# Weight and input prologue restaged: six gate/up slots, a separate w_down buffer, first-group x preloaded, permute work re-dealt between engines

A Trainium2 kernel in raw Bass, reviewed for correctness before it was run.

## The reference

~~~python
import numpy as np
import jax
import jax.numpy as jnp
def _softmax(x, axis=-1):
    return jax.nn.softmax(x, axis=axis)
def _gelu(x):
    return jax.nn.gelu(x, approximate=True)
def _silu(x):
    return jax.nn.silu(x)
def _sigmoid(x):
    return jax.nn.sigmoid(x)
def _layernorm(x, axis=-1, eps=1e-05):
    m = jnp.mean(x, axis=axis, keepdims=True)
    v = jnp.var(x, axis=axis, keepdims=True)
    return (x - m) / jnp.sqrt(v + eps)
def _scatter_add(tgt, idx, src, axis=0):
    return tgt.at[idx].add(src)
def _segment_sum(src, seg, n):
    return jax.ops.segment_sum(src, seg, n)
kernel_name = 'mk_adaln_ffn_d1_seqx_r8_fa4d2c'
def setup_inputs(seed: int=0):
    np.random.seed(seed)
    _w = jnp.asarray
    def _rec_inputs():
        import jax
        import jax.numpy as jnp
        _rk = jax.random.key(seed)
        x = -0.000125 + 0.9999 * jax.random.normal(jax.random.fold_in(_rk, 1), (128, 32, 512), jnp.float32)
        _lenS = 32 - jax.random.randint(jax.random.fold_in(_rk, 7), (128,), 0, max(1, 32 // 4) + 1, jnp.int32)
        _lenS2 = 32 - jax.random.randint(jax.random.fold_in(_rk, 8), (128,), 0, max(1, 32 // 4) + 1, jnp.int32)
        cond_128 = 0.0061147 + 1.02565 * jax.random.normal(jax.random.fold_in(_rk, 11), (128, 128), jnp.float32)
        fside_S_0 = -0.022604 + 0.987366 * jax.random.normal(jax.random.fold_in(_rk, 12), (32,), jnp.float32)
        return (x, cond_128, fside_S_0)
    x, cond_128, fside_S_0 = _rec_inputs()
    def _L0_cond_setup():
        import jax, jax.numpy as jnp
        import numpy as np
        from jax import lax
        N, C_IN, L = (32, 32, 512)
        C_OUT, K, GROUPS = (32, 9, 4)
        C_DIM, PAD, STRIDE = (128, 4, 1)
        key = jax.random.key(seed)
        k1, k2, k3, k4, k5 = jax.random.split(key, 5)
        x = jax.random.normal(k1, (N, C_IN, L), dtype=jnp.float32)
        c = jax.random.normal(k2, (N, C_DIM), dtype=jnp.float32)
        weight = jax.random.normal(k3, (C_OUT, C_IN // GROUPS, K), dtype=jnp.float32)
        c_weight = jax.random.normal(k4, (C_OUT, C_DIM), dtype=jnp.float32)
        bias = jax.random.normal(k5, (C_OUT,), dtype=jnp.float32)
        return {'x': x, 'c': c, 'weight': weight, 'c_weight': c_weight, 'bias': bias}
    _L0_cond_all = _L0_cond_setup()
    _L0_cond_in = {k: v for k, v in _L0_cond_all.items() if k in ('weight', 'c_weight')}
    del _L0_cond_all
    def _L0_ffn_setup():
        import jax, jax.numpy as jnp
        import numpy as np
        D = 512
        F = 1376
        B, S = (4, 256)
        key = jax.random.key(seed)
        k_x, k_g, k_u, k_d = jax.random.split(key, 4)
        scale = 0.02
        return {'x': jax.random.normal(k_x, (B, S, D), dtype=jnp.float32), 'W_gate': jax.random.normal(k_g, (F, D), dtype=jnp.float32) * scale, 'W_up': jax.random.normal(k_u, (F, D), dtype=jnp.float32) * scale, 'W_down': jax.random.normal(k_d, (D, F), dtype=jnp.float32) * scale}
    _L0_ffn_all = _L0_ffn_setup()
    _L0_ffn_in = {k: v for k, v in _L0_ffn_all.items() if k in ('W_gate', 'W_up', 'W_down')}
    del _L0_ffn_all
    return {'x': x, 'cond_128': cond_128, 'fside_S_0': fside_S_0, 'L0_cond_weight': _L0_cond_in['weight'], 'L0_cond_c_weight': _L0_cond_in['c_weight'], 'L0_ffn_W_gate': _L0_ffn_in['W_gate'], 'L0_ffn_W_up': _L0_ffn_in['W_up'], 'L0_ffn_W_down': _L0_ffn_in['W_down']}
def reference(x, cond_128, fside_S_0, L0_cond_weight, L0_cond_c_weight, L0_ffn_W_gate, L0_ffn_W_up, L0_ffn_W_down):
    import jax
    import jax.numpy as jnp
    def _L0_cond_ref(x, c, weight, c_weight, bias):
        import jax, jax.numpy as jnp
        import numpy as np
        from jax import lax
        N, C_IN, L = (32, 32, 512)
        C_OUT, K, GROUPS = (32, 9, 4)
        C_DIM, PAD, STRIDE = (128, 4, 1)
        out = lax.conv_general_dilated(x, weight, window_strides=(STRIDE,), padding=[(PAD, PAD)], dimension_numbers=('NCH', 'OIH', 'NCH'), feature_group_count=GROUPS)
        ctx = jnp.einsum('nd,od->no', c, c_weight)
        out = out + ctx[:, :, None] + bias[None, :, None]
        return out
    def _L0_ffn_ref(x, W_gate, W_up, W_down):
        import jax, jax.numpy as jnp
        import numpy as np
        D = 512
        F = 1376
        B, S = (4, 256)
        out_shape = x.shape[:-1] + (W_down.shape[0],)
        xt = x.reshape(-1, x.shape[-1])
        up = xt @ W_up.T
        gate = jax.nn.silu(xt @ W_gate.T)
        y = gate * up @ W_down.T
        return y.reshape(out_shape)
    x = x + _L0_ffn_ref(_L0_cond_ref(x, cond_128, L0_cond_weight, L0_cond_c_weight, fside_S_0), L0_ffn_W_gate, L0_ffn_W_up, L0_ffn_W_down)
    return x
_drawn_inputs = setup_inputs
def setup_inputs(seed=0):
    import zlib
    import numpy as np
    out = dict(_drawn_inputs(seed))
    spreads = {}
    factors = {}
    for name, (base, spread) in spreads.items():
        noise = np.random.default_rng([zlib.crc32(name.encode()), seed]).standard_normal(out[name].shape)
        drawn = base * np.exp(spread * noise) if base else spread * noise
        out[name] = jnp.asarray(drawn.astype(out[name].dtype))
    for name, factor in factors.items():
        out[name] = (out[name] * factor).astype(out[name].dtype)
    return out
~~~

## The kernel before

This version passed the check below.

~~~python
from contextlib import ExitStack
import concourse.bass as bass
from concourse import mybir
F32 = mybir.dt.float32
F32R = mybir.dt.float32r
BF16 = mybir.dt.bfloat16
ALU = mybir.AluOpType
ACT = mybir.ActivationFunctionType
P = 128
def adaln_ffn(nc, x, cond, bias, conv_w, ctx_w, w_gate, w_up, w_down, out):
    N, CH, L = x.shape
    _, CG, TAPS = conv_w.shape
    F = w_gate.shape[0]
    G = CH // CG
    PAD = TAPS // 2
    R = P // CG
    KC = L // P
    JJ = P // R
    WB = 4
    STEPS = L // R // WB
    TOK = WB * P
    OB = TOK // N
    FC = -(-F // P)
    HEAD_P = R - PAD
    HEAD0 = HEAD_P * CG
    HALO = TAPS - 1
    QN = HALO + R
    TB0 = (R - HALO) * CG
    ROW = L + PAD
    assert N == P and CG == 8 and R == 16 and KC == 4 and QN % 2 == 0 and CH * CG * TAPS == conv_w.shape[0] * conv_w.shape[1] * conv_w.shape[2]
    def width(fc):
        return min(P, F - fc * P)
    GU_LOADS = -(-FC // 2)
    LOADS = 2 * GU_LOADS + KC
    GU_UNITS = 2 * FC
    D_PARTS = -(-FC // 4)
    UNITS = GU_UNITS + KC * D_PARTS
    UNITS_PER_STEP = 3
    NAT = max(2 * ROW, F)
    NSLOT = 3
    NPERM = 3
    PERM_AHEAD = 2
    def unit_load(u):
        if u < GU_UNITS:
            return (u // FC) * GU_LOADS + (u % FC) // 2
        return 2 * GU_LOADS + (u - GU_UNITS) // D_PARTS
    def last_unit(load):
        return max(u for u in range(UNITS) if unit_load(u) == load)
    def permuter(u):
        return ("ACT", "ACT", "ACT", "POOL")[u % 4]
    def permuted(u):
        return sum(permuter(v) == permuter(u) for v in range(u + 1))
    def units_of(k):
        return range(UNITS_PER_STEP * k, min(UNITS_PER_STEP * (k + 1), UNITS))
    with ExitStack() as ctx:
        def sb(name, shape, dt=F32, stack=ctx):
            return stack.enter_context(nc.sbuf_tensor(name, shape, dt))
        def ps(name, shape):
            return ctx.enter_context(nc.psum_tensor(name, shape, F32))
        def sem(name):
            return ctx.enter_context(nc.semaphore(name))
        wgu_hi = sb("wgu_hi", [P, KC, 2, F], F32R)
        wgu_lo = sb("wgu_lo", [P, KC, 2, F], F32R)
        wd_hi = sb("wd_hi", [P, FC, L], F32R)
        wd_lo = sb("wd_lo", [P, FC, L], F32R)
        with ExitStack() as early:
            w_nat = sb("w_nat", [P, NSLOT, NAT], F32, early)
            w_perm = sb("w_perm", [P, NPERM, L], F32, early)
        h_hi = sb("h_hi", [P, KC, TOK], F32R)
        h_lo = sb("h_lo", [P, KC, TOK], F32R)
        g_hi = sb("g_hi", [P, 2, TOK], F32R)
        g_lo = sb("g_lo", [P, 2, TOK], F32R)
        stage = sb("stage", [P, 2, KC, TOK])
        x_in = sb("x_in", [P, CG, P])
        x_blk = sb("x_blk", [P, WB, R, CG])
        xt_hi = sb("xt_hi", [P, (2 * WB + 1) * P], F32R)
        xt_lo = sb("xt_lo", [P, (2 * WB + 1) * P], F32R)
        win = sb("win", [P, JJ, P])
        head = sb("head", [P, P])
        act_f = sb("act_f", [P, TOK])
        res = sb("res", [P, OB, L])
        ctxb = sb("ctxb", [P, G, P])
        toep = sb("toep", [P, G, QN, CG])
        ta_hi = sb("ta_hi", [P, P], F32R)
        ta_lo = sb("ta_lo", [P, P], F32R)
        tb_hi = sb("tb_hi", [P, P], F32R)
        tb_lo = sb("tb_lo", [P, P], F32R)
        ident = sb("ident", [P, P])
        ctx_w_rep = res[:, 0, :].rearrange("d (g p o) -> d g p o", g=G, p=R)
        cond_nat = res[:, 1, 0:P]
        cond_t = res[:, 1, P:2 * P]
        ctx_w_nat = res[0:CH, 1, 256:384]
        conv_w_t = res[0:CG * TAPS, 1, 384:384 + 3 * CH // 2].bitcast(BF16).rearrange("k (a o) -> k a o", a=3)
        conv_w_nat = res[0:CH, 1, 432:432 + CG * TAPS]
        conv_w_rest = res[0:CG * TAPS, 2, 160:160 + 2 * CH].rearrange("k (a o) -> k a o", a=2)
        SEL_W = QN + R - 1
        select = res[0:CG * TAPS, 2, 0:CG * SEL_W // 2].bitcast(BF16).rearrange("k (s c) -> k s c", c=CG)
        bias_nat = res[0:1, 2, 320:320 + CH]
        ones = res[0:1, 2, 352:352 + P]
        bias_rep = res[0:1, 3, :].rearrange("d (g p o) -> d g p o", g=G, p=R)
        acc = ps("acc", [P, OB, L])
        gate_ps = ps("gate_ps", [P, TOK])
        up_ps = ps("up_ps", [P, TOK])
        xt_ps = ps("xt_ps", [P, WB * P])
        conv_ps = ps("conv_ps", [P, WB * P])
        small_in = sem("small_in")
        consts = sem("consts")
        setup_t = sem("setup_t")
        parts = sem("parts")
        setup_c = sem("setup_c")
        setup_mm = sem("setup_mm")
        setup_done = sem("setup_done")
        w_loaded = [sem(f"w_loaded{i}") for i in range(NSLOT)]
        w_wrapped = sem("w_wrapped")
        w_permuted = {e: sem(f"w_permuted_{e}") for e in ("ACT", "POOL")}
        w_turned = sem("w_turned")
        w_hi_done = sem("w_hi_done")
        acc_free = sem("acc_free")
        x_loaded = sem("x_loaded")
        blocking = sem("blocking")
        x_blocked = sem("x_blocked")
        x_turned = sem("x_turned")
        xt_hi_done = sem("xt_hi_done")
        xt_lo_done = sem("xt_lo_done")
        t_hi_done = sem("t_hi_done")
        t_lo_done = sem("t_lo_done")
        conv_done = sem("conv_done")
        conv_out = sem("conv_out")
        staged = [sem(f"staged{i}") for i in range(KC)]
        h_hi_done = sem("h_hi_done")
        h_lo_done = sem("h_lo_done")
        h_read = sem("h_read")
        gate_done = sem("gate_done")
        sig_done = sem("sig_done")
        silu_done = sem("silu_done")
        up_done = sem("up_done")
        g_done = sem("g_done")
        g_hi_done = sem("g_hi_done")
        g_lo_done = sem("g_lo_done")
        g_read = sem("g_read")
        y_done = sem("y_done")
        res_loaded = [sem(f"res_loaded{i}") for i in range(OB)]
        y_stored = [sem(f"y_stored{i}") for i in range(OB)]
        def weight_views(u, wgu, wd):
            bank = acc[:, u % OB, :].rearrange("p (i f) -> p i f", f=P)
            if u < GU_UNITS:
                which, fc = u // FC, u % FC
                w = width(fc)
                return [(wgu[:, :, which, fc * P:fc * P + w], bank[:, :, 0:w])]
            dq, part = (u - GU_UNITS) // D_PARTS, (u - GU_UNITS) % D_PARTS
            f0, f1 = 4 * part, min(4 * part + 4, F // P)
            views = [(wd[:, f0:f1, dq * P:(dq + 1) * P], bank[:, 0:f1 - f0, :])]
            if part == D_PARTS - 1 and F % P:
                views.append((wd[0:F % P, f1, dq * P:(dq + 1) * P], bank[0:F % P, f1 - f0, :]))
            return views
        CPG = STEPS + 1
        LD = 16
        def split3(hi_w, lo_w, hi_x, lo_x):
            return ((hi_w, hi_x), (lo_w, hi_x), (hi_w, lo_x))
        def copy_block(eng, k):
            r0 = (k % 2) * WB * R
            eng.tensor_copy(x_blk[:], x_in[:, :, r0:r0 + WB * R].rearrange("n c (b r) -> n b r c", r=R)
                            ).then_inc(x_blocked, 1)
        def load_x(eng, grp, i):
            eng.dma_start(x_in[:], x[:, bass.ds(grp * CG, CG), i * P:(i + 1) * P]).then_inc(x_loaded, LD)
        def permute_w(eng, copy, u):
            n, w, at = unit_load(u), width(u % FC), (u % FC) % 2 * ROW + PAD
            eng.wait_ge(w_wrapped, n + 1)
            if u >= NPERM:
                eng.wait_ge(w_turned, u - NPERM + 1)
            copy(w_perm[0:w, u % NPERM, :].rearrange("f (i p j) -> f i p j", i=KC, p=R),
                 w_nat[0:w, n % NSLOT, at:at + L].rearrange("f (i j p) -> f i p j", i=KC, p=R)
                 ).then_inc(w_permuted[permuter(u)], 1)
        def load_w(eng, n):
            if n >= NSLOT:
                eng.wait_ge(w_turned, last_unit(n - NSLOT) + 1)
            slot = w_nat[:, n % NSLOT, :]
            if n < 2 * GU_LOADS:
                w, j = (w_gate, w_up)[n // GU_LOADS], n % GU_LOADS
                rows = min(2 * P, F - 2 * P * j)
                if rows == 2 * P:
                    dst = slot[:, 0:2 * ROW].rearrange("p (c l) -> p c l", c=2)[:, :, 0:L]
                    src = w[2 * P * j:2 * P * j + rows, :].rearrange("(c p) l -> p c l", p=P)
                else:
                    dst, src = slot[0:rows, 0:L], w[2 * P * j:2 * P * j + rows, :]
            else:
                dq = n - 2 * GU_LOADS
                dst, src = slot[:, 0:F], w_down[dq * P:(dq + 1) * P, :]
            eng.dma_start(dst, src).then_inc(w_loaded[n % NSLOT], LD)
        def windows(grp, i):
            if isinstance(grp, int) and i in (1, 2):
                return res[:, 2 * i - 2:2 * i, :].rearrange("p a (w n) -> p (a w) n", n=P)
            return win
        block = ctx.enter_context(nc.Block())
        @block.sync
        def _(sp):
            def stage_chunk(grp, i):
                sp.wait_ge(conv_out, CPG * grp + 2 * i + 3)
                for o in range(CG):
                    sp.dma_start(stage[:, o // OB, i, (o % OB) * P:(o % OB + 1) * P],
                                 windows(grp, i)[o:P:CG, :, :]).then_inc(staged[i], LD)
            def load_res(blk):
                for tt in range(OB):
                    sp.dma_start(res[:, tt, :], x[:, bass.ds(blk * OB + tt, 1), :]).then_inc(res_loaded[tt], LD)
            def store_y(blk, last=False):
                for tt in range(OB):
                    sp.wait_ge(acc_free, UNITS + OB * blk + tt + 1)
                    sp.dma_start(out[:, bass.ds(blk * OB + tt, 1), :], res[:, tt, :]).then_inc(y_stored[tt], LD)
                for tt in range(OB):
                    sp.wait_ge(y_stored[tt], LD * (blk + 1))
                if not last:
                    load_res(blk + 1)
            sp.dma_start(conv_w_nat, conv_w.rearrange("o c k -> o (c k)")).then_inc(small_in, LD)
            sp.dma_start(ctx_w_nat, ctx_w).then_inc(small_in, LD)
            sp.dma_start(cond_nat, cond).then_inc(small_in, LD)
            sp.dma_start(bias_nat, bias.rearrange("(a o) -> a o", a=1)).then_inc(small_in, LD)
            load_x(sp, 0, 0)
            for n in range(NSLOT):
                load_w(sp, n)
            for i in range(KC):
                stage_chunk(0, i)
            for i in (1, 2):
                sp.wait_ge(staged[i], LD * CG)
            load_res(0)
            def iteration(g, conv):
                if conv:
                    sp.wait_ge(x_blocked, STEPS * (g + 1))
                    load_x(sp, g + 1, 0)
                store_y(2 * g)
                if conv:
                    for i in range(KC):
                        if i < KC - 1:
                            sp.wait_ge(x_blocked, STEPS * (g + 1) + 2 * i + 2)
                            load_x(sp, g + 1, i + 1)
                        if i == 0:
                            sp.wait_ge(h_lo_done, 2 * KC * (g + 1))
                        stage_chunk(g + 1, i)
                store_y(2 * g + 1, last=not conv)
            with sp.Fori(0, G - 1) as g:
                iteration(g, True)
            iteration(G - 1, False)
        @block.gpsimd
        def _(pool):
            pool.memset(ident[:], 0.0).then_inc(consts, 1)
            pool.memset(res[0:CG * TAPS, 2, 0:CG * SEL_W // 2], 0.0).then_inc(consts, 1)
            pool.memset(ones, 1.0).then_inc(consts, 1)
            pool.memset(tb_hi[:, 0:TB0].bitcast(F32), 0.0).then_inc(consts, 1)
            pool.memset(tb_lo[:, 0:TB0].bitcast(F32), 0.0).then_inc(consts, 1)
            pool.wait_ge(consts, 5)
            pool.affine_select(out=ident[:], in_=ident[:], compare_op=ALU.not_equal, fill=1.0, base=0,
                               pattern=[[-1, P]], channel_multiplier=1).then_inc(consts, 1)
            sel = select[:, R - 1:R - 1 + TAPS, :]
            pool.affine_select(out=sel, in_=sel, compare_op=ALU.not_equal, fill=1.0, base=0,
                               pattern=[[-1, TAPS], [-TAPS, CG]], channel_multiplier=1).then_inc(consts, 1)
            def block_x(grp, k):
                if k % 2 == 0:
                    pool.wait_ge(x_loaded, LD * (KC * grp + k // 2 + 1))
                pool.wait_ge(x_turned, STEPS * grp + k)
                pool.sem_inc(blocking, 1)
                copy_block(pool, k)
            def wrap_w(n):
                pool.wait_ge(w_loaded[n % NSLOT], LD * (n // NSLOT + 1))
                both = n % GU_LOADS < GU_LOADS - 1 or FC % 2 == 0
                rows = P if both else width(FC - 1)
                v = w_nat[0:rows, n % NSLOT, 0:2 * ROW].rearrange("f (c l) -> f c l", c=2)[:, 0:2 if both else 1, :]
                pool.tensor_copy(v[:, :, L:ROW], v[:, :, 0:PAD]).then_inc(w_wrapped, 1)
            wrap_w(0)
            for k in range(STEPS):
                if k < STEPS - 1:
                    block_x(0, k + 1)
                for u in units_of(k):
                    ahead = u + PERM_AHEAD
                    if ahead < GU_UNITS:
                        if unit_load(ahead) != unit_load(ahead - 1):
                            wrap_w(unit_load(ahead))
                        if permuter(ahead) == "POOL":
                            permute_w(pool, pool.tensor_copy, ahead)
            with pool.Fori(0, G - 1) as g:
                for k in range(STEPS):
                    block_x(g + 1, k)
        @block.tensor
        def _(pe):
            def setup_transposes():
                pe.wait_ge(consts, 7)
                pe.wait_ge(small_in, 4 * LD)
                pe.transpose(xt_ps[0:CG * TAPS, 0:CH], conv_w_nat, ident[0:CH, 0:CH])
                pe.transpose(xt_ps[:, P:P + CH], ctx_w_nat, ident[0:CH, 0:CH])
                pe.transpose(xt_ps[:, 2 * P:3 * P], cond_nat, ident[:]).then_inc(setup_t, 1)
            def setup_products():
                pe.wait_ge(setup_c, 1)
                for q in range(QN):
                    bank, at = (gate_ps, up_ps)[q // (QN // 2)], (q % (QN // 2)) * CH
                    first = QN - 1 - q
                    for n in range(3):
                        mm = pe.matmul(bank[:, at:at + CH], select[:, first:first + R, :], conv_w_t[:, n, :],
                                       start=n == 0, stop=n == 2)
                mm.then_inc(setup_mm, 1)
                for g in range(G):
                    pe.matmul(conv_ps[:, g * P:(g + 1) * P], ctx_w_rep[:, g, :, :], cond_t, start=True, stop=False)
                    mm = pe.matmul(conv_ps[:, g * P:(g + 1) * P], bias_rep[:, g, :, :], ones, start=False, stop=True)
                mm.then_inc(setup_mm, 1)
            def turn_x(grp, k):
                pe.wait_ge(x_blocked, STEPS * grp + k + 1)
                if isinstance(grp, int) and k == 0:
                    pe.wait_ge(setup_c, 1)
                else:
                    pe.wait_ge(xt_lo_done, STEPS * grp + k)
                for b in range(WB):
                    mm = pe.transpose(xt_ps[:, b * P:(b + 1) * P], x_blk[:, b, :, :], ident[:])
                mm.then_inc(x_turned, 1)
            def conv_head(grp):
                pe.wait_ge(t_lo_done, grp + 1)
                pe.wait_ge(xt_lo_done, STEPS * grp + 1)
                if isinstance(grp, int):
                    pe.wait_ge(setup_done, 2)
                else:
                    pe.wait_ge(conv_out, CPG * grp)
                passes = split3(tb_hi, tb_lo, xt_hi, xt_lo)
                for n, (t, v) in enumerate(passes):
                    mm = pe.matmul(conv_ps[:, 0:P], t[:], v[:, 0:P], start=n == 0, stop=n == 2)
                mm.then_inc(conv_done, 1)
            def conv_step(grp, k):
                pe.wait_ge(xt_lo_done, STEPS * grp + min(k + 2, STEPS))
                pe.wait_ge(conv_out, CPG * grp + k + 1)
                at = (k % 2) * WB * P
                for n, (t, v) in enumerate(split3(ta_hi, ta_lo, xt_hi, xt_lo)):
                    pe.matmul(conv_ps[:], t[:], v[:, at:at + WB * P], start=n == 0, stop=False)
                cols = (WB if k < STEPS - 1 else WB - 1) * P
                for n, (t, v) in enumerate(split3(tb_hi, tb_lo, xt_hi, xt_lo)):
                    mm = pe.matmul(conv_ps[:, 0:cols], t[:], v[:, at + P:at + P + cols], start=False, stop=n == 2)
                mm.then_inc(conv_done, 1)
            def turn_w(u):
                n = unit_load(u)
                slot = w_nat[:, n % NSLOT, :]
                if u >= OB:
                    pe.wait_ge(acc_free, u - OB + 1)
                if u < GU_UNITS:
                    pe.wait_ge(w_permuted[permuter(u)], permuted(u))
                    fc = u % FC
                    w = width(fc)
                    for i in range(KC):
                        mm = pe.transpose(acc[:, u % OB, i * P:i * P + w], w_perm[0:w, u % NPERM, i * P:(i + 1) * P],
                                          ident[0:w, 0:w])
                else:
                    pe.wait_ge(w_loaded[n % NSLOT], LD * (n // NSLOT + 1))
                    part = (u - GU_UNITS) % D_PARTS
                    for s, fc in enumerate(range(4 * part, min(4 * part + 4, FC))):
                        w = width(fc)
                        mm = pe.transpose(acc[0:w, u % OB, s * P:(s + 1) * P], slot[:, fc * P:fc * P + w], ident[:])
                mm.then_inc(w_turned, 1)
            def product(bank, which, f, fresh_at=None, last_read=False, mark_first=False):
                w = width(f)
                for i in range(KC):
                    if fresh_at is not None:
                        pe.wait_ge(h_lo_done, fresh_at + i + 1)
                    for n, (wt, hv) in enumerate(split3(wgu_hi, wgu_lo, h_hi, h_lo)):
                        mm = pe.matmul(bank[0:w, :], wt[:, i, which, f * P:f * P + w], hv[:, i, :],
                                       start=i == 0 and n == 0, stop=i == KC - 1 and n == 2)
                        if mark_first and i == 0 and n == 0:
                            mm.then_inc(g_read, 1)
                    if last_read and i < KC - 1:
                        mm.then_inc(h_read, 1)
                return mm
            def down(t, blk, half, f):
                pe.wait_ge(g_lo_done, t + 1)
                w = width(f)
                for tt in range(OB):
                    if f == 0:
                        pe.wait_ge(acc_free, UNITS - OB + OB * blk + tt + 1)
                    at = slice(tt * P, (tt + 1) * P)
                    for n, (gs, wt) in enumerate(((g_hi, wd_hi), (g_hi, wd_lo), (g_lo, wd_hi))):
                        mm = pe.matmul(acc[:, tt, :], gs[0:w, (half * FC + f) % 2, at], wt[0:w, f, :], start=f == 0 and n == 0, stop=f == FC - 1 and n == 2)
                    if f == FC - 1 and tt < OB - 1:
                        mm.then_inc(y_done, 1)
                mm.then_inc(g_read, 1)
            setup_transposes()
            turn_x(0, 0)
            setup_products()
            for k in range(STEPS):
                if k < STEPS - 1:
                    turn_x(0, k + 1)
                for u in units_of(k):
                    turn_w(u)
                if k == 0:
                    conv_head(0)
                conv_step(0, k)
            for u in range(UNITS_PER_STEP * STEPS, UNITS):
                turn_w(u)
            pe.wait_ge(acc_free, UNITS)
            product(gate_ps, 0, 0, fresh_at=0).then_inc(gate_done, 1)
            product(up_ps, 1, 0, mark_first=True).then_inc(up_done, 1)
            def iteration(g, conv):
                for half in range(2):
                    blk = 2 * g + half
                    for f in range(FC):
                        t = blk * FC + f
                        nf = (f + 1) % FC
                        more = conv or half == 0 or f < FC - 1
                        if more:
                            pe.wait_ge(silu_done, t + 1)
                            product(gate_ps, 0, nf, fresh_at=KC * (blk + 1) if nf == 0 else None).then_inc(gate_done, 1)
                        if conv and half == 1 and f < STEPS:
                            turn_x(g + 1, f)
                        if more:
                            pe.wait_ge(g_done, t + 1)
                            product(up_ps, 1, nf, last_read=nf == FC - 1).then_inc(up_done, 1)
                        if conv and half == 1 and f == 0:
                            conv_head(g + 1)
                        if conv and half == 1 and 1 <= f <= STEPS:
                            conv_step(g + 1, f - 1)
                        down(t, blk, half, f)
            with pe.Fori(0, G - 1) as g:
                iteration(g, True)
            iteration(G - 1, False)
        @block.scalar
        def _(act):
            def hi(dst, src):
                return act.activation(dst, src, ACT.Copy)
            def split_toep(grp):
                if isinstance(grp, int):
                    act.wait_ge(setup_done, 1)
                else:
                    act.wait_ge(conv_done, CPG * grp)
                hi(ta_hi[:], toep[:, bass.ds(grp, 1), HALO:QN, :])
                hi(tb_hi[:, TB0:P], toep[:, bass.ds(grp, 1), 0:HALO, :]).then_inc(t_hi_done, 1)
            def split_x(grp, k):
                if k >= 2:
                    act.wait_ge(conv_done, CPG * grp + k)
                elif not isinstance(grp, int):
                    act.wait_ge(conv_done, CPG * grp)
                act.wait_ge(x_turned, STEPS * grp + k + 1)
                at = (k % 2) * WB * P
                last = hi(xt_hi[:, at:at + WB * P], xt_ps[:])
                if k % 2 == 0 and k > 0:
                    last = hi(xt_hi[:, 2 * WB * P:], xt_ps[:, 0:P])
                last.then_inc(xt_hi_done, 1)
            def split_w(u):
                act.wait_ge(w_turned, u + 1)
                for dst, src in weight_views(u, wgu_hi, wd_hi):
                    last = hi(dst, src)
                last.then_inc(w_hi_done, 1)
            def split_h(grp, half, first=False):
                blk = 2 * grp + half
                for i in range(KC):
                    act.wait_ge(staged[i], LD * CG * (grp + 1))
                    if first:
                        act.wait_ge(w_turned, UNITS)
                    elif i < KC - 1:
                        act.wait_ge(h_read, (KC - 1) * (blk - 1) + i + 1)
                    else:
                        act.wait_ge(up_done, FC * blk)
                    hi(h_hi[:, i, :], stage[:, half, i, :]).then_inc(h_hi_done, 1)
            def sigmoid(s, f, first=False):
                act.wait_ge(gate_done, s + 1)
                if not first:
                    act.wait_ge(g_lo_done, s)
                w = width(f)
                act.activation(act_f[0:w, :], gate_ps[0:w, :], ACT.Sigmoid).then_inc(sig_done, 1)
            def split_g(s, f, slot, first=False):
                act.wait_ge(g_done, s + 1)
                if not first:
                    act.wait_ge(g_read, s)
                w = width(f)
                hi(g_hi[0:w, slot, :], act_f[0:w, :]).then_inc(g_hi_done, 1)
            def weights(u):
                ahead = u + PERM_AHEAD
                if ahead < GU_UNITS and permuter(ahead) == "ACT":
                    permute_w(act, hi, ahead)
                split_w(u)
                for n in range(NSLOT, LOADS):
                    if last_unit(n - NSLOT) == u:
                        load_w(act, n)
            act.wait_ge(consts, 7)
            act.activation(head[0:1, 0:1], ones[0:1, 0:1], ACT.Sigmoid)
            split_x(0, 0)
            for u in range(PERM_AHEAD):
                if permuter(u) == "ACT":
                    permute_w(act, hi, u)
            split_toep(0)
            for k in range(STEPS):
                if k < STEPS - 1:
                    split_x(0, k + 1)
                if k % 2 == 0 and k < STEPS - 2:
                    act.wait_ge(x_blocked, k + 2)
                    load_x(act, 0, k // 2 + 1)
                for u in units_of(k):
                    weights(u)
            for u in range(UNITS_PER_STEP * STEPS, UNITS):
                weights(u)
            split_h(0, 0, first=True)
            sigmoid(0, 0, first=True)
            split_g(0, 0, 0, first=True)
            def iteration(g, conv):
                for half in range(2):
                    for f in range(FC):
                        s, nf = (2 * g + half) * FC + f + 1, (f + 1) % FC
                        if conv or half == 0 or f < FC - 1:
                            sigmoid(s, nf)
                            if conv and half == 0 and f == 0:
                                split_toep(g + 1)
                            if conv and half == 1 and f < STEPS:
                                split_x(g + 1, f)
                            if nf == FC - 1 and half == 0:
                                split_h(g, 1)
                            if nf == FC - 1 and half == 1 and conv:
                                split_h(g + 1, 0)
                            split_g(s, nf, (half * FC + f + 1) % 2)
            with act.Fori(0, G - 1) as g:
                iteration(g, True)
            iteration(G - 1, False)
        @block.vector
        def _(dve):
            def lo(dst, src, hi_part):
                return dve.tensor_tensor(dst, src, hi_part.bitcast(F32), ALU.subtract)
            def turn_small():
                dve.wait_ge(setup_t, 1)
                for n in range(3):
                    rest = xt_ps[0:CG * TAPS, 0:CH] if n == 0 else conv_w_rest[:, n - 1, :]
                    dve.tensor_copy(conv_w_t[:, n, :], rest).then_inc(parts, 1)
                    if n < 2:
                        dve.wait_ge(parts, 2 * n + 1)
                        dve.tensor_tensor(conv_w_rest[:, n, :], rest, conv_w_t[:, n, :], ALU.subtract).then_inc(parts, 1)
                        dve.wait_ge(parts, 2 * n + 2)
                dve.tensor_copy(cond_t, xt_ps[:, 2 * P:3 * P])
                dve.tensor_copy(ctx_w_rep, xt_ps[:, P:P + CH].rearrange("d (g a o) -> d g a o", g=G, a=1)
                                .broadcast_to([P, G, R, CG]))
                dve.wait_ge(small_in, 4 * LD)
                dve.tensor_copy(bias_rep, bias_nat.rearrange("d (g a o) -> d g a o", g=G, a=1)
                                .broadcast_to([1, G, R, CG])).then_inc(setup_c, 1)
            def finish_setup():
                dve.wait_ge(setup_mm, 1)
                for n, bank in enumerate((gate_ps, up_ps)):
                    q0 = n * (QN // 2)
                    last = dve.tensor_copy(toep[:, :, q0:q0 + QN // 2, :],
                                           bank[:, 0:QN // 2 * CH].rearrange("p (q g o) -> p g q o", g=G, o=CG))
                last.then_inc(setup_done, 1)
                dve.wait_ge(setup_mm, 2)
                dve.tensor_copy(ctxb[:].rearrange("p g n -> p (g n)"), conv_ps[:]).then_inc(setup_done, 1)
            def split_toep(grp):
                if isinstance(grp, int):
                    dve.wait_ge(setup_done, 2)
                dve.wait_ge(t_hi_done, grp + 1)
                lo(ta_lo[:].rearrange("p (q o) -> p q o", o=CG), toep[:, bass.ds(grp, 1), HALO:QN, :],
                   ta_hi[:].rearrange("p (q o) -> p q o", o=CG))
                lo(tb_lo[:, TB0:P], toep[:, bass.ds(grp, 1), 0:HALO, :], tb_hi[:, TB0:P]).then_inc(t_lo_done, 1)
            def split_x(grp, k):
                dve.wait_ge(xt_hi_done, STEPS * grp + k + 1)
                at = (k % 2) * WB * P
                last = lo(xt_lo[:, at:at + WB * P], xt_ps[:], xt_hi[:, at:at + WB * P])
                if k % 2 == 0 and k > 0:
                    last = lo(xt_lo[:, 2 * WB * P:], xt_ps[:, 0:P], xt_hi[:, 2 * WB * P:])
                last.then_inc(xt_lo_done, 1)
            def split_w(u):
                dve.wait_ge(w_hi_done, u + 1)
                for (dst, src), (hi_part, _) in zip(weight_views(u, wgu_lo, wd_lo), weight_views(u, wgu_hi, wd_hi)):
                    last = lo(dst, src, hi_part)
                last.then_inc(acc_free, 1)
            def read_head(grp):
                dve.wait_ge(conv_done, CPG * grp + 1)
                dve.tensor_tensor(head[HEAD0:P, :], conv_ps[HEAD0:P, 0:P], ctxb[HEAD0:P, bass.ds(grp, 1), :],
                                  ALU.add).then_inc(conv_out, 1)
            def read_conv(grp, k):
                i = k // 2
                if k % 2 == 0 and isinstance(grp, int):
                    if i == KC - 1:
                        dve.wait_ge(staged[0], LD * CG)
                elif k % 2 == 0 and i > 0:
                    dve.wait_ge(staged[i - 1], LD * CG * (grp + 1))
                elif k % 2 == 0:
                    dve.wait_ge(staged[KC - 1], LD * CG * grp)
                dve.wait_ge(conv_done, CPG * grp + k + 2)
                to = windows(grp, i)
                w0, n = (k % 2) * WB, WB if k < STEPS - 1 else WB - 1
                last = dve.tensor_tensor(to[:, w0:w0 + n, :], conv_ps[:, 0:n * P].rearrange("p (w n) -> p w n", w=n),
                                         ctxb[:, bass.ds(grp, 1), :].broadcast_to([P, n, P]), ALU.add)
                if k == STEPS - 1:
                    dve.tensor_tensor(to[0:HEAD0, JJ - 1, :], conv_ps[0:HEAD0, n * P:(n + 1) * P],
                                      ctxb[0:HEAD0, bass.ds(grp, 1), :], ALU.add)
                    dve.wait_ge(conv_out, CPG * grp + 1)
                    last = dve.tensor_copy(to[HEAD0:P, JJ - 1, :], head[HEAD0:P, :])
                last.then_inc(conv_out, 1)
            def split_h(blk, half):
                for i in range(KC):
                    dve.wait_ge(h_hi_done, KC * blk + i + 1)
                    lo(h_lo[:, i, :], stage[:, half, i, :], h_hi[:, i, :]).then_inc(h_lo_done, 1)
            def silu(s, f):
                dve.wait_ge(sig_done, s + 1)
                w = width(f)
                dve.tensor_tensor(act_f[0:w, :], gate_ps[0:w, :], act_f[0:w, :], ALU.mult).then_inc(silu_done, 1)
            def gated(s, f):
                dve.wait_ge(up_done, s + 1)
                dve.wait_ge(silu_done, s + 1)
                w = width(f)
                dve.tensor_tensor(act_f[0:w, :], up_ps[0:w, :], act_f[0:w, :], ALU.mult).then_inc(g_done, 1)
            def split_g(s, f, slot):
                dve.wait_ge(g_hi_done, s + 1)
                w = width(f)
                lo(g_lo[0:w, slot, :], act_f[0:w, :], g_hi[0:w, slot, :]).then_inc(g_lo_done, 1)
            def add_residual(blk):
                for tt in range(OB):
                    dve.wait_ge(res_loaded[tt], LD * (blk + 1))
                    if tt < OB - 1:
                        dve.wait_ge(y_done, (OB - 1) * blk + tt + 1)
                    else:
                        dve.wait_ge(g_read, FC * (blk + 1) + 1)
                    dve.tensor_tensor(res[:, tt, :], acc[:, tt, :], res[:, tt, :], ALU.add).then_inc(acc_free, 1)
            dve.wait_ge(x_loaded, LD)
            copy_block(dve, 0)
            turn_small()
            split_x(0, 0)
            finish_setup()
            split_toep(0)
            for k in range(STEPS):
                if k < STEPS - 1:
                    split_x(0, k + 1)
                for u in units_of(k):
                    split_w(u)
                if k == 0:
                    read_head(0)
                read_conv(0, k)
            for u in range(UNITS_PER_STEP * STEPS, UNITS):
                split_w(u)
            split_h(0, 0)
            silu(0, 0)
            gated(0, 0)
            split_g(0, 0, 0)
            def iteration(g, conv):
                for half in range(2):
                    blk = 2 * g + half
                    for f in range(FC):
                        s, nf = blk * FC + f + 1, (f + 1) % FC
                        if conv or half == 0 or f < FC - 1:
                            silu(s, nf)
                            if conv and half == 0 and f == 0:
                                split_toep(g + 1)
                            if conv and half == 1 and f < STEPS:
                                split_x(g + 1, f)
                            if nf == FC - 1 and (half == 0 or conv):
                                split_h(blk + 1, 1 - half)
                            gated(s, nf)
                            if conv and half == 1 and f == 0:
                                read_head(g + 1)
                            if conv and half == 1 and 1 <= f <= STEPS:
                                read_conv(g + 1, f - 1)
                            split_g(s, nf, (half * FC + f + 1) % 2)
                    add_residual(blk)
            with dve.Fori(0, G - 1) as g:
                iteration(g, True)
            iteration(G - 1, False)
_INS = ["x", "cond_128", "fside_S_0", "L0_cond_weight", "L0_cond_c_weight", "L0_ffn_W_gate", "L0_ffn_W_up", "L0_ffn_W_down"]
def kernel(**inputs):
    import numpy as np
    import concourse.bacc as bacc
    from concourse.bass_utils import run_bass_kernel_spmd
    nc = bacc.Bacc("TRN2", target_bir_lowering=False, num_devices=1)
    arrays, args = {}, []
    for name in _INS:
        a = np.ascontiguousarray(inputs[name])
        arrays[f"in_{name}"] = a
        args.append(nc.dram_tensor(f"in_{name}", a.shape, mybir.dt.from_np(a.dtype), kind="ExternalInput").ap())
    args.append(nc.dram_tensor("out_y", inputs["x"].shape, F32, kind="ExternalOutput").ap())
    adaln_ffn(nc, *args)
    r = run_bass_kernel_spmd(nc, [arrays], core_ids=[0])
    return r.results[0]["out_y"]
~~~

## The change

The change takes memory waits out of the prologue. Natural-layout gate/up weights get six double-chunk slots, the last three x chunks of group 0 get their own buffer `x_first`, and all of `w_down` lands in `wd_nat`, so most loads are issued before their consumers need them. No net SBUF is added: `w_nat`, `w_perm` and `x_first` lie under the later `wd_hi`/`wd_lo`, and `wd_nat` lies under `h_hi`, `h_lo`, `g_hi` and `g_lo`. One permute in three now runs on GpSimd instead of one in four, and each first-group x load has its own semaphore.

~~~diff
--- before.py
+++ after.py
@@ -35,10 +35,9 @@
     GU_UNITS = 2 * FC
     D_PARTS = -(-FC // 4)
     UNITS = GU_UNITS + KC * D_PARTS
     UNITS_PER_STEP = 3
-    NAT = max(2 * ROW, F)
-    NSLOT = 3
+    NSLOT = 6
     NPERM = 3
     PERM_AHEAD = 2
     def unit_load(u):
         if u < GU_UNITS:
@@ -46,9 +45,9 @@
         return 2 * GU_LOADS + (u - GU_UNITS) // D_PARTS
     def last_unit(load):
         return max(u for u in range(UNITS) if unit_load(u) == load)
     def permuter(u):
-        return ("ACT", "ACT", "ACT", "POOL")[u % 4]
+        return ("ACT", "POOL", "ACT")[u % 3]
     def permuted(u):
         return sum(permuter(v) == permuter(u) for v in range(u + 1))
     def units_of(k):
         return range(UNITS_PER_STEP * k, min(UNITS_PER_STEP * (k + 1), UNITS))
@@ -60,13 +59,16 @@
         def sem(name):
             return ctx.enter_context(nc.semaphore(name))
         wgu_hi = sb("wgu_hi", [P, KC, 2, F], F32R)
         wgu_lo = sb("wgu_lo", [P, KC, 2, F], F32R)
+        with ExitStack() as early:
+            w_nat = sb("w_nat", [P, NSLOT, 2, ROW], F32, early)
+            w_perm = sb("w_perm", [P, NPERM, L], F32, early)
+            x_first = sb("x_first", [P, KC - 1, CG, P], F32, early)
         wd_hi = sb("wd_hi", [P, FC, L], F32R)
         wd_lo = sb("wd_lo", [P, FC, L], F32R)
         with ExitStack() as early:
-            w_nat = sb("w_nat", [P, NSLOT, NAT], F32, early)
-            w_perm = sb("w_perm", [P, NPERM, L], F32, early)
+            wd_nat = sb("wd_nat", [P, KC, F], F32, early)
         h_hi = sb("h_hi", [P, KC, TOK], F32R)
         h_lo = sb("h_lo", [P, KC, TOK], F32R)
         g_hi = sb("g_hi", [P, 2, TOK], F32R)
         g_lo = sb("g_lo", [P, 2, TOK], F32R)
@@ -110,13 +112,15 @@
         setup_c = sem("setup_c")
         setup_mm = sem("setup_mm")
         setup_done = sem("setup_done")
         w_loaded = [sem(f"w_loaded{i}") for i in range(NSLOT)]
+        wd_loaded = [sem(f"wd_loaded{i}") for i in range(KC)]
         w_wrapped = sem("w_wrapped")
         w_permuted = {e: sem(f"w_permuted_{e}") for e in ("ACT", "POOL")}
         w_turned = sem("w_turned")
         w_hi_done = sem("w_hi_done")
         acc_free = sem("acc_free")
+        x_first_loaded = [sem(f"x_first_loaded{i}") for i in range(KC)]
         x_loaded = sem("x_loaded")
         blocking = sem("blocking")
         x_blocked = sem("x_blocked")
         x_turned = sem("x_turned")
@@ -156,37 +160,34 @@
         CPG = STEPS + 1
         LD = 16
         def split3(hi_w, lo_w, hi_x, lo_x):
             return ((hi_w, hi_x), (lo_w, hi_x), (hi_w, lo_x))
-        def copy_block(eng, k):
+        def x_place(grp, i):
+            return x_first[:, i - 1] if isinstance(grp, int) and i > 0 else x_in[:]
+        def load_x(eng, grp, i):
+            eng.dma_start(x_place(grp, i), x[:, bass.ds(grp * CG, CG), i * P:(i + 1) * P]
+                          ).then_inc(x_first_loaded[i] if isinstance(grp, int) else x_loaded, LD)
+        def copy_block(eng, grp, k):
             r0 = (k % 2) * WB * R
-            eng.tensor_copy(x_blk[:], x_in[:, :, r0:r0 + WB * R].rearrange("n c (b r) -> n b r c", r=R)
+            eng.tensor_copy(x_blk[:], x_place(grp, k // 2)[:, :, r0:r0 + WB * R].rearrange("n c (b r) -> n b r c", r=R)
                             ).then_inc(x_blocked, 1)
-        def load_x(eng, grp, i):
-            eng.dma_start(x_in[:], x[:, bass.ds(grp * CG, CG), i * P:(i + 1) * P]).then_inc(x_loaded, LD)
         def permute_w(eng, copy, u):
-            n, w, at = unit_load(u), width(u % FC), (u % FC) % 2 * ROW + PAD
+            n, w = unit_load(u), width(u % FC)
             eng.wait_ge(w_wrapped, n + 1)
             if u >= NPERM:
                 eng.wait_ge(w_turned, u - NPERM + 1)
             copy(w_perm[0:w, u % NPERM, :].rearrange("f (i p j) -> f i p j", i=KC, p=R),
-                 w_nat[0:w, n % NSLOT, at:at + L].rearrange("f (i j p) -> f i p j", i=KC, p=R)
+                 w_nat[0:w, n % NSLOT, u % FC % 2, PAD:ROW].rearrange("f (i j p) -> f i p j", i=KC, p=R)
                  ).then_inc(w_permuted[permuter(u)], 1)
         def load_w(eng, n):
             if n >= NSLOT:
                 eng.wait_ge(w_turned, last_unit(n - NSLOT) + 1)
-            slot = w_nat[:, n % NSLOT, :]
-            if n < 2 * GU_LOADS:
-                w, j = (w_gate, w_up)[n // GU_LOADS], n % GU_LOADS
-                rows = min(2 * P, F - 2 * P * j)
-                if rows == 2 * P:
-                    dst = slot[:, 0:2 * ROW].rearrange("p (c l) -> p c l", c=2)[:, :, 0:L]
-                    src = w[2 * P * j:2 * P * j + rows, :].rearrange("(c p) l -> p c l", p=P)
-                else:
-                    dst, src = slot[0:rows, 0:L], w[2 * P * j:2 * P * j + rows, :]
+            w, j = (w_gate, w_up)[n // GU_LOADS], n % GU_LOADS
+            rows = w[2 * P * j:min(2 * P * (j + 1), F), :]
+            if rows.shape[0] == 2 * P:
+                dst, src = w_nat[:, n % NSLOT, :, 0:L], rows.rearrange("(c p) l -> p c l", p=P)
             else:
-                dq = n - 2 * GU_LOADS
-                dst, src = slot[:, 0:F], w_down[dq * P:(dq + 1) * P, :]
+                dst, src = w_nat[0:rows.shape[0], n % NSLOT, 0, 0:L], rows
             eng.dma_start(dst, src).then_inc(w_loaded[n % NSLOT], LD)
         def windows(grp, i):
             if isinstance(grp, int) and i in (1, 2):
                 return res[:, 2 * i - 2:2 * i, :].rearrange("p a (w n) -> p (a w) n", n=P)
@@ -214,9 +215,16 @@
             sp.dma_start(ctx_w_nat, ctx_w).then_inc(small_in, LD)
             sp.dma_start(cond_nat, cond).then_inc(small_in, LD)
             sp.dma_start(bias_nat, bias.rearrange("(a o) -> a o", a=1)).then_inc(small_in, LD)
             load_x(sp, 0, 0)
-            for n in range(NSLOT):
+            load_w(sp, 0)
+            load_x(sp, 0, 1)
+            load_w(sp, 1)
+            load_w(sp, 2)
+            load_x(sp, 0, 2)
+            load_w(sp, 3)
+            load_x(sp, 0, 3)
+            for n in range(4, NSLOT):
                 load_w(sp, n)
             for i in range(KC):
                 stage_chunk(0, i)
             for i in (1, 2):
@@ -252,20 +260,25 @@
             sel = select[:, R - 1:R - 1 + TAPS, :]
             pool.affine_select(out=sel, in_=sel, compare_op=ALU.not_equal, fill=1.0, base=0,
                                pattern=[[-1, TAPS], [-TAPS, CG]], channel_multiplier=1).then_inc(consts, 1)
             def block_x(grp, k):
-                if k % 2 == 0:
-                    pool.wait_ge(x_loaded, LD * (KC * grp + k // 2 + 1))
+                if isinstance(grp, int):
+                    pool.wait_ge(x_first_loaded[k // 2], LD)
+                elif k % 2 == 0:
+                    pool.wait_ge(x_loaded, LD * (KC * (grp - 1) + k // 2 + 1))
                 pool.wait_ge(x_turned, STEPS * grp + k)
                 pool.sem_inc(blocking, 1)
-                copy_block(pool, k)
+                copy_block(pool, grp, k)
             def wrap_w(n):
                 pool.wait_ge(w_loaded[n % NSLOT], LD * (n // NSLOT + 1))
                 both = n % GU_LOADS < GU_LOADS - 1 or FC % 2 == 0
                 rows = P if both else width(FC - 1)
-                v = w_nat[0:rows, n % NSLOT, 0:2 * ROW].rearrange("f (c l) -> f c l", c=2)[:, 0:2 if both else 1, :]
+                v = w_nat[0:rows, n % NSLOT, 0:2 if both else 1, :]
                 pool.tensor_copy(v[:, :, L:ROW], v[:, :, 0:PAD]).then_inc(w_wrapped, 1)
             wrap_w(0)
+            for u in range(PERM_AHEAD):
+                if permuter(u) == "POOL":
+                    permute_w(pool, pool.tensor_copy, u)
             for k in range(STEPS):
                 if k < STEPS - 1:
                     block_x(0, k + 1)
                 for u in units_of(k):
@@ -330,9 +343,8 @@
                     mm = pe.matmul(conv_ps[:, 0:cols], t[:], v[:, at + P:at + P + cols], start=False, stop=n == 2)
                 mm.then_inc(conv_done, 1)
             def turn_w(u):
                 n = unit_load(u)
-                slot = w_nat[:, n % NSLOT, :]
                 if u >= OB:
                     pe.wait_ge(acc_free, u - OB + 1)
                 if u < GU_UNITS:
                     pe.wait_ge(w_permuted[permuter(u)], permuted(u))
@@ -341,13 +353,14 @@
                     for i in range(KC):
                         mm = pe.transpose(acc[:, u % OB, i * P:i * P + w], w_perm[0:w, u % NPERM, i * P:(i + 1) * P],
                                           ident[0:w, 0:w])
                 else:
-                    pe.wait_ge(w_loaded[n % NSLOT], LD * (n // NSLOT + 1))
+                    dq = n - 2 * GU_LOADS
+                    pe.wait_ge(wd_loaded[dq], LD)
                     part = (u - GU_UNITS) % D_PARTS
                     for s, fc in enumerate(range(4 * part, min(4 * part + 4, FC))):
                         w = width(fc)
-                        mm = pe.transpose(acc[0:w, u % OB, s * P:(s + 1) * P], slot[:, fc * P:fc * P + w], ident[:])
+                        mm = pe.transpose(acc[0:w, u % OB, s * P:(s + 1) * P], wd_nat[:, dq, fc * P:fc * P + w], ident[:])
                 mm.then_inc(w_turned, 1)
             def product(bank, which, f, fresh_at=None, last_read=False, mark_first=False):
                 w = width(f)
                 for i in range(KC):
@@ -466,11 +479,14 @@
                 ahead = u + PERM_AHEAD
                 if ahead < GU_UNITS and permuter(ahead) == "ACT":
                     permute_w(act, hi, ahead)
                 split_w(u)
-                for n in range(NSLOT, LOADS):
+                for n in range(NSLOT, 2 * GU_LOADS):
                     if last_unit(n - NSLOT) == u:
                         load_w(act, n)
+                        if n == 2 * GU_LOADS - 1:
+                            for dq in range(KC):
+                                act.dma_start(wd_nat[:, dq, :], w_down[dq * P:(dq + 1) * P, :]).then_inc(wd_loaded[dq], LD)
             act.wait_ge(consts, 7)
             act.activation(head[0:1, 0:1], ones[0:1, 0:1], ACT.Sigmoid)
             split_x(0, 0)
             for u in range(PERM_AHEAD):
@@ -479,11 +495,8 @@
             split_toep(0)
             for k in range(STEPS):
                 if k < STEPS - 1:
                     split_x(0, k + 1)
-                if k % 2 == 0 and k < STEPS - 2:
-                    act.wait_ge(x_blocked, k + 2)
-                    load_x(act, 0, k // 2 + 1)
                 for u in units_of(k):
                     weights(u)
             for u in range(UNITS_PER_STEP * STEPS, UNITS):
                 weights(u)
@@ -603,10 +616,10 @@
                         dve.wait_ge(y_done, (OB - 1) * blk + tt + 1)
                     else:
                         dve.wait_ge(g_read, FC * (blk + 1) + 1)
                     dve.tensor_tensor(res[:, tt, :], acc[:, tt, :], res[:, tt, :], ALU.add).then_inc(acc_free, 1)
-            dve.wait_ge(x_loaded, LD)
-            copy_block(dve, 0)
+            dve.wait_ge(x_first_loaded[0], LD)
+            copy_block(dve, 0, 0)
             turn_small()
             split_x(0, 0)
             finish_setup()
             split_toep(0)
~~~

## The check

The check is the build for the chip, then a run in the instruction-level simulator with its race detector on. The run must end, and the outputs must be finite and agree with the reference within bounds. The ways it can end:

A. it passes
B. a data race: two accesses to the same memory (SBUF, PSUM or DRAM) that nothing orders, a PSUM bank conflict among them
C. a semaphore race: a wait that different increments can meet, or an increment or clear that is not ordered with a wait and can change what the wait sees
D. deadlock or hang: instructions wait on each other for ever, whether the build finds the cycle, the simulator stops, or the run times out
E. NaN or inf turns up in an output or on the way
F. wrong values: finite, but they differ from the reference by more than the check allows
G. a read of memory that was never written or still holds another tile's data, or an access out of bounds
H. the build refuses the kernel: no space, an operand or instruction that the hardware rules do not allow, or a check of the builder such as low-precision accumulation
I. the chip stops the program with an error

## The review, before the run

Constants: FC=11, GU_LOADS=6, GU_UNITS=22, UNITS=34, STEPS=8, ROW=516, NSLOT=6.

**Overlays (highest risk).** Per partition, `w_nat` is 6·2·516·4 = 24768 B, `w_perm` 6144 and `x_first` 12288, so 43200 in all. This fits under `wd_hi`+`wd_lo` (45056). `wd_nat` is 22016 B and ends inside `g_lo`, below `stage` at offset 24576. Peak use stays about 211968 B, under the roughly 208 KiB (212992 B) that the Trainium skill's SBUF page leaves after the descriptor scratch.

- `wd_hi` is first written by ACT in `split_w(22)`, behind `act.wait_ge(w_turned, u + 1)` = 23. PE reached that count only after `turn_w(0..21)`, each behind `pe.wait_ge(w_permuted[permuter(u)], permuted(u))`. Every permute followed its wrap, and every wrap followed its load. All `w_nat` accesses are therefore ordered before the write.
- `wd_lo` covers the tail of slot 5, `w_perm` and `x_first`. DVE writes it after `w_hi_done` 23, so the PE reads of `w_perm` are over.
- For `x_first`, the last reader is Pool's copy 7. DVE has already run `split_x(0, 7)` in step 6. That chain is `x_blocked` 8 → `turn_x(0,7)` → `x_turned` 8 → `xt_hi_done` 8. `split_w(22)` comes in step 7, so this is ordered too.
- `wd_nat` is read by PE up to `w_turned` 34. `split_h(0, 0, first=True)` waits for `UNITS`. `h_lo`, `g_hi` and `g_lo` follow from there.

**Slot reuse.** Loads 6..11 are issued after units 1, 3, 5, 7, 9 and 10. These are exactly `last_unit(0..5)`, and `w_turned` covers both permutes of each slot. The second 16 on `w_loaded[i]` cannot arrive before the first wait has passed. Load 11 at unit 10 also issues the four `w_down` loads, one semaphore each, matched by `pe.wait_ge(wd_loaded[dq], LD)`.

**Permute counts.** ACT does 0,2,3,5,6,…,21. Pool does 1,4,…,19, with unit 1 in its new prologue loop, so nothing is skipped or done twice. The slot rule `u - NPERM + 1` still guards `w_perm`.

**Deadlock.** In step k Pool runs `block_x(0,k+1)`, then wraps, then `permute(3k+4)`, which waits `w_turned >= 3k+2`. PE needs `block_x(0,k+1)`, `permute(3k)` and `permute(3k+1)` to get there, all issued earlier. ACT's `permute(3k+2)` needs a wrap that Pool issues in the first unit of the same step at the latest, and `w_turned >= 3k`. No cycle was found. `wrap_w(6)` occurs in Pool step 3, while its load goes out in step 0.

**x loads.** In group 0, k=0,1 read `x_in` and k=2..7 read `x_first[0..2]`, each behind its own semaphore. Later groups wait `LD * (KC * (grp - 1) + k // 2 + 1)`, which gives 16..64 for group 1. This matches `x_loaded`, which group 0 no longer increments. `load_x(sp, g + 1, 0)` waits for `x_blocked` 8, so `x_in` is free. Dropping ACT's `x_blocked` waits loses no ordering, since group 0's chunks 1 to 3 now land in `x_first` and `x_in` is not reloaded within group 0.

**Shapes.** `w_nat[..., u % FC % 2, PAD:ROW]` is 512 wide, the same bytes as the old `at`. Units 10 and 21 use chunk 0 and 96 rows, matching the load and the wrap. `wd_nat` is written in full, so there are no uninitialised reads. `NAT` has no remaining use.

**Numerics and PSUM.** Both permuters copy fp32 to fp32. The split, accumulation flags, banks and `acc_free` protocol are untouched.

**Least trusted place.** The `wd_lo` over `x_first` overlay is the weakest, because it rests on a transitive chain through four engines with no wait of its own. Smaller doubts are the partial index `x_first[:, i - 1]` on a four-dimensional tensor, and `grp - 1` on a loop expression. The latter has a precedent in `(blk - 1)`.

Chances: A 89%, B 4%, C 1%, D 2%, E 0.5%, F 1%, G 0.5%, H 2%, I 0%.

Forecast: A.

## The result

The version passed the check.

## An earlier try

An earlier version of this change deadlocked:

~~~text
DeadlockException: Deadlock detected!
simulate(): machine quiescent with 35 timeline(s) still parked — deadlock:
  core 0 I-2936: parked on SemWait { wait: SyncWait { sync_type: semaphore, id: 120, ant_name: Some("w_turned"), wait_mode: sem_ge_imm, wait_value: Some(2), wait_reg: None }, receive_overhead_ns: 8 }
  core 0 I-2938: parked on DeviceAcquire { device: Engine { engine: Activation, component: WAIT_STAGE }, role: OTHER, parts: DeviceParts { mask: 65535, mode: 0 } }
  core 0 I-3589: parked on SemWait { wait: SyncWait { sync_type: semaphore, id: 121, ant_name: Some("w_hi_done"), wait_mode: sem_ge_imm, wait_value: Some(2), wait_reg: None }, receive_overhead_ns: 7 }
  core 0 I-3591: parked on DeviceAcquire { device: Engine { engine: DVE, component: WAIT_STAGE }, role: OTHER, parts: DeviceParts { mask: 65535, mode: 0 } }
  core 0 I-3593: parked on DeviceAcquire { device: Engine { engine: DVE, component: WAIT_STAGE }, role: OTHER, parts: DeviceParts { mask: 65535, mode: 0 } }
  core 0 I-3595: parked on DeviceAcquire { device: Engine { engine: DVE, component: WAIT_STAGE }, role: OTHER, parts: DeviceParts { mask: 65535, mode: 0 } }
[cut]
~~~

From that version to this one:

~~~diff
--- before.py
+++ after.py
@@ -275,6 +275,9 @@
                 v = w_nat[0:rows, n % NSLOT, 0:2 if both else 1, :]
                 pool.tensor_copy(v[:, :, L:ROW], v[:, :, 0:PAD]).then_inc(w_wrapped, 1)
             wrap_w(0)
+            for u in range(PERM_AHEAD):
+                if permuter(u) == "POOL":
+                    permute_w(pool, pool.tensor_copy, u)
             for k in range(STEPS):
                 if k < STEPS - 1:
                     block_x(0, k + 1)
~~~

## Which parts matter

Each of these was run through the same check:

- the change without its part at lines 160 to 188 (from `def copy_block(eng, k):`) of the kernel before: was refused by the build ("IndexError: slice (Some(0), Some(1032), None) for dimension 1 is out of range [0, 2] for [128, 2, 516] /   line 678, in kernel: adaln_ffn(nc, *args) /   line 199, in adaln_ffn: @block.sync")
- the change without its part at lines 218 to 268 (from `for n in range(NSLOT):`) of the kernel before: was refused by the build ("IndexError: slice (Some(0), Some(1032), None) for dimension 2 is out of range [0, 2] for [128, 6, 2, 516] /   line 663, in kernel: adaln_ffn(nc, *args) /   line 243, in adaln_ffn: @block.gpsimd")
- the change without its part at lines 470 to 608 (from `for n in range(NSLOT, LOADS):`) of the kernel before: was refused by the build ("IndexError: tuple index out of range /   line 428, in adaln_ffn: @block.scalar /   line 500, in _: weights(u)")

## Why

The evidence that decides most is the earlier try. It lacked only Pool's prologue loop, and it deadlocked.

**Unit 1's permute.** The new deal `("ACT", "POOL", "ACT")[u % 3]` gives unit 1 to Pool. The step loops permute only `ahead = u + PERM_AHEAD`, so they start at unit 2. Units 0 and 1 belong to the prologues. Under the old deal both were ACT's, and ACT's prologue was enough.

In the earlier try Pool's code ran `wrap_w(0)`, then in step 0 `block_x(0, 1)`, `wrap_w(1)`, `wrap_w(2)` and `permute_w` of unit 4, its first permute. That permute waits at `eng.wait_ge(w_turned, u - NPERM + 1)` for 4 − 3 + 1 = 2. PE's code reaches `turn_w(1)` after `turn_w(0)`. It waits there for `w_permuted["POOL"]` to reach 1, ahead of the transposes that would bring `w_turned` to 2. PE thus waits for Pool's first permute, and Pool's first permute waits for PE.

The printed lines fit. I-2936 is parked on `w_turned` at 2, a value that ACT's `split_w(1)` and Pool's permute of unit 4 both await. I-3589 is parked on `w_hi_done` at 2, as DVE's `split_w(1)` would be. The PE line and any line that can be pinned to Pool are not in the part shown, so those ends of the cycle are read from the code. The three added lines restore the missing increment, and this version passes.

**`w_nat`, `w_perm` and `x_first` under `wd_hi`/`wd_lo`.** The first overwrite is `split_w(22)`, behind `act.wait_ge(w_turned, u + 1)` = 23. All 22 gate/up transposes, and so every permute, wrap and load behind them, come first. `x_first` has no direct wait. DVE runs `split_x(0, 7)` in step 6 and `split_w(22)` in step 7, and `split_x(0, 7)` depends on Pool's copy 7. Moving w_down's units ahead of that split would remove this chain (not run).

**`wd_nat` under the `h`/`g` tensors.** Its loads go out at unit 10, while `w_nat` is still in use, so it could not share that region. Its readers end at `w_turned` 34, and ACT's first `h_hi` write waits for `UNITS`. Placing it over `w_nat` would have collided (not run).

**x semaphores.** Four group-0 loads may now be in flight together. The Trainium skill's page on DMA bandwidth and descriptors warns that two in-flight DMAs sharing one semaphore can satisfy a wait early. Here each has its own `x_first_loaded[i]`. Later groups wait for `LD * (KC * (grp - 1) + k // 2 + 1)`. Keeping `KC * grp` would ask for 80 when only 16 had arrived, and SP's next load itself waits for Pool's copies, so it would hang (not run).

**Slots.** Loads 6 to 11 go out after units 1, 3, 5, 7, 9 and 10, each behind `last_unit(n - NSLOT) + 1`. A slot's second 16 therefore cannot precede its first wait.

**Parts left out.** All three runs were refused with `IndexError`: two on the new `w_nat` shape, one on a load number of 12 or more in the two-entry weight tuple. They show that the parts depend on each other in shape and in load numbering. They say nothing about ordering.

The evidence does not settle whether six slots are needed, whether the change is faster, or how each untested slip would have surfaced.

## On a chip

The pass leaves open whether the prologue actually gets faster on a chip; nothing shown measures that. Early satisfaction of a load wait, described on the Trainium skill's page on DMA bandwidth and descriptors, is avoided by the code itself: the concurrent x and w_down loads have one semaphore each, and a `w_loaded` slot is reloaded only after its previous contents were turned.

## The review in hindsight

The forecast was right. The deciding step was the permute count: "Pool does 1,4,…,19, with unit 1 in its new prologue loop, so nothing is skipped or done twice." That is the very place where the earlier try deadlocked. The Deadlock paragraph backs it up, since at k = 0 `permute(3k+1)` is unit 1 and "all issued earlier" holds only because of the prologue.

One small gap: that paragraph checks ACT's `permute(3k+2)` but not `permute(3k+3)`, which ACT runs at unit 3k+1. It waits for `w_turned` 3k+1, and Pool issues its wrap before Pool's own `permute(3k+4)`, so it closes the same way.

The review put least trust in the `x_first` overlay. The chain it gave there holds in the code, and the run raised no race.

## What to carry to other kernels

When work units are re-dealt between engines in a pipeline that runs ahead, list every unit below the look-ahead distance and check that its new owner has a prologue that performs it; the earlier try shows one missing unit stopping the whole machine. When serial loads become concurrent and each is still awaited on its own, give each load in flight its own semaphore, and rebase every later wait that used to count the loads that moved away.
